# A change to a kernel

A Trainium2 kernel in raw Bass for eight cores. Each change is traced through the code before it is run; then its result is given, and at the end why.

## The inputs

From the reference program:

~~~python
kernel_name = 'mk_conv_seq_d1_conv_nchw512_aa349c'
_drawn_inputs = setup_inputs
def setup_inputs(seed: int = 0):
    np.random.seed(seed)
    _w = jnp.asarray
    def _rec_inputs():
        import jax
        import jax.numpy as jnp
        _gk = jax.random.key(seed)
        x = -0.000125 + 0.9999 * jax.random.normal(jax.random.fold_in(_gk, 1), (4, 512, 128, 128), jnp.float32)
        return x
    x = _rec_inputs()
    def _L0_conv_setup():
        import jax, jax.numpy as jnp
        import numpy as np
        DIM = 512
        NB = 8
        BS = DIM // NB
        MODES = (64, 33)
        LAM = 0.01
        B, H, W = (4, 128, 128)
        def _complex_linear(zr, zi, wr, wi, br, bi):
            yr = jnp.einsum('bhwni,nij->bhwnj', zr, wr) - jnp.einsum('bhwni,nij->bhwnj', zi, wi) + br
            yi = jnp.einsum('bhwni,nij->bhwnj', zr, wi) + jnp.einsum('bhwni,nij->bhwnj', zi, wr) + bi
            return (yr, yi)
        def _softshrink(y, lam):
            return jnp.sign(y) * jnp.maximum(jnp.abs(y) - lam, 0.0)
        key = jax.random.key(seed)
        ks = jax.random.split(key, 10)
        f32 = jnp.float32
        return {'x': jax.random.normal(ks[0], (B, DIM, H, W), dtype=f32), 'w1_real': jax.random.normal(ks[1], (NB, BS, BS), dtype=f32) * 0.02, 'w1_imag': jax.random.normal(ks[2], (NB, BS, BS), dtype=f32) * 0.02, 'b1_real': jax.random.normal(ks[3], (NB, BS), dtype=f32) * 0.02, 'b1_imag': jax.random.normal(ks[4], (NB, BS), dtype=f32) * 0.02, 'w2_real': jax.random.normal(ks[5], (NB, BS, BS), dtype=f32) * 0.02, 'w2_imag': jax.random.normal(ks[6], (NB, BS, BS), dtype=f32) * 0.02, 'b2_real': jax.random.normal(ks[7], (NB, BS), dtype=f32) * 0.02, 'b2_imag': jax.random.normal(ks[8], (NB, BS), dtype=f32) * 0.02, 'fuse_w': jax.random.normal(ks[9], (DIM, DIM), dtype=f32) * 0.02}
    _L0_conv_all = _L0_conv_setup()
    _L0_conv_in = {k: v for k, v in _L0_conv_all.items() if k in ('w1_real', 'w1_imag', 'b1_real', 'b1_imag', 'w2_real', 'w2_imag', 'b2_real', 'b2_imag', 'fuse_w', )}
    del _L0_conv_all
    return {
        "x": x,
        "L0_conv_w1_real": _L0_conv_in["w1_real"],
        "L0_conv_w1_imag": _L0_conv_in["w1_imag"],
        "L0_conv_b1_real": _L0_conv_in["b1_real"],
        "L0_conv_b1_imag": _L0_conv_in["b1_imag"],
        "L0_conv_w2_real": _L0_conv_in["w2_real"],
        "L0_conv_w2_imag": _L0_conv_in["w2_imag"],
        "L0_conv_b2_real": _L0_conv_in["b2_real"],
        "L0_conv_b2_imag": _L0_conv_in["b2_imag"],
        "L0_conv_fuse_w": _L0_conv_in["fuse_w"],
    }
def setup_inputs(seed=0):
    import zlib
    import numpy as np
    out = dict(_drawn_inputs(seed))
    spreads = {}
    factors = {'L0_conv_w1_real': 8.0,
     'L0_conv_w1_imag': 8.0,
     'L0_conv_b1_real': 8.0,
     'L0_conv_b1_imag': 8.0,
     'L0_conv_w2_real': 8.0,
     'L0_conv_w2_imag': 8.0,
     'L0_conv_b2_real': 8.0,
     'L0_conv_b2_imag': 8.0}
    for name, (base, spread) in spreads.items():
        noise = np.random.default_rng([zlib.crc32(name.encode()), seed]).standard_normal(out[name].shape)
        drawn = base * np.exp(spread * noise) if base else spread * noise
        out[name] = jnp.asarray(drawn.astype(out[name].dtype))
    for name, factor in factors.items():
        out[name] = (out[name] * factor).astype(out[name].dtype)
    return out
~~~

## The kernel

This version passes the check below.

~~~python
from contextlib import ExitStack
import concourse.bass as bass
from concourse import mybir
B, C, H, W = 4, 512, 128, 128
NB, BS = 8, 64
KH, KW = 64, 33
LAM = 0.01
P = 128
CORES = 8
CB = C // P
HO = H * B // CORES
R2 = 2 * KW
SN = 96
NCONST = R2 + 5 * P
FIRST = CB - 1
XC = 16
XB = 4
X_CHUNKS = P // XC
S1_C = 8
S1_JOBS = P // S1_C
S2_JOBS = (KW + 7) // 8
LN = 352
L_JOBS = KH * KW // LN
T_JOBS = 5
KN = KW - 1
I1_KW = 4
I1_JOBS = KN // (2 * I1_KW)
EB = 2
MLP_ORDER = (("s2", 0), ("z", 0), ("s2", 1), ("z", 1), ("l1", 0), ("s2", 2), ("z", 2), ("l1", 1), ("l2", 0), ("s2", 3), ("z", 3),
             ("l1", 2), ("s2", 4), ("z", 4), ("l2", 1), ("l1", 3), ("z", 5), ("l2", 2), ("l1", 4), ("l2", 3), ("l1", 5),
             ("t", 0), ("t", 1), ("l2", 4), ("l2", 5))
I2_BEFORE = (("l1", 2), ("l2", 2), ("l2", 3))
ETB = 3
TH = 4
TP = TH * W
TILES = HO // TH
AHEAD = [(0, k) for k in range(FIRST)] + [(1, 0), (1, 1), (0, CB - 1), (1, 2)]
PIECES = AHEAD + [(m, k) for m in range(TILES) for k in range(CB) if (m, k) not in AHEAD]
TURN = {piece: n for n, piece in enumerate(PIECES)}
def forward_jobs():
    last = CB - 1
    jobs = [("s1", j, 0) for j in range(S1_JOBS)]
    def last_rows_back(cb):
        return [("i1", 3, cb), ("i0", 0, cb)]
    for cb in range(CB):
        next_s1 = iter([("s1", j, cb + 1) for j in range(S1_JOBS)] if cb < last else [])
        def some_s1(n=1):
            return [job for _, job in zip(range(n), next_s1)]
        for stage, j in MLP_ORDER:
            if cb == last and (stage, j) in I2_BEFORE:
                jobs.append(("i2", I2_BEFORE.index((stage, j)), cb))
            if (stage, j) == ("s2", 0) or stage in ("l1", "l2"):
                jobs += some_s1()
            jobs.append((stage, j, cb))
            if cb == last and (stage, j) == ("s2", 0):
                jobs += last_rows_back(cb - 1)
        if cb < last:
            jobs += [("i1", 0, cb)] + some_s1() + [("i1", 1, cb), ("t", 2, cb), ("t", 3, cb), ("t", 4, cb)]
            jobs += some_s1(S1_JOBS) + [("i1", 2, cb)] + (last_rows_back(cb) if cb < last - 1 else [])
        else:
            jobs += [("i1", 0, cb), ("i1", 1, cb), ("t", 2, cb), ("t", 3, cb), ("t", 4, cb), ("i1", 2, cb)] + last_rows_back(cb)
            jobs += [("mix", 0, cb)] + [("i2", j, cb) for j in range(FIRST, len(AHEAD))] + [("mix", 1, cb)]
    return jobs
def slots():
    free, slot_of, before, user = [0, 1, 2, 3], [], [], {}
    for n, (stage, _, _) in enumerate(JOBS):
        if stage == "z":
            slot_of.append(None)
            before.append(None)
            continue
        slot = free.pop(0)
        if stage != "mix":
            free.append(slot)
        slot_of.append(slot)
        before.append(user.get(slot))
        user[slot] = n
    return slot_of, before, free
JOBS = forward_jobs()
SLOT, BEFORE, I2_SLOTS = slots()
DONE = {job: n + 1 for n, job in enumerate(job for job in JOBS if job[0] != "z")}
def spectral_mix(nc, xw, xp, mlp, bias, fuse_t, const, out, spill):
    fp32 = mybir.dt.float32
    fp32r = mybir.dt.float32r
    ALU = mybir.AluOpType
    ACT = mybir.ActivationFunctionType
    spill_store = spill.rearrange("h (r m) c -> (h r) m c", r=2)
    spill_load = spill.rearrange("h m c -> m h c")
    with ExitStack() as ctx:
        def sb(name, shape, dt=fp32):
            return ctx.enter_context(nc.sbuf_tensor(name, shape, dt))
        def sem(name):
            return ctx.enter_context(nc.semaphore(name))
        cst = sb("cst", [P, NCONST])
        f_w = cst[:, 0:SN]
        f_hr, f_hi, g_h, g_w, ident = [cst[:, R2 + P * n:R2 + P * (n + 1)] for n in range(5)]
        g_parts = sb("g_parts", [P, 2, W], fp32r)
        fuse_raw = sb("fuse_raw", [P, CB, C])
        fuse_hi = sb("fuse_hi", [P, CB, C], fp32r)
        fuse_lo = sb("fuse_lo", [P, CB, C], fp32r)
        mlp_w = sb("mlp_w", [P, 4, P])
        mlp_hi = sb("mlp_hi", [P, 4, P], fp32r)
        mlp_lo = sb("mlp_lo", [P, 4, P], fp32r)
        mlp_b = sb("mlp_b", [P, 4])
        shrink_b = sb("shrink_b", [P, 2, 2])
        zero = sb("zero", [P, 4, BS])
        xbuf = sb("xbuf", [P, XB, XC * H])
        xc = xbuf[:, :, :].rearrange("p n (c h) -> p n c h", h=H)
        xt = xbuf[:, :, :].rearrange("p n (k q) -> p n k q", k=CB)
        modes = sb("modes", [P, 2, KW * KH])
        modes_k = modes[:, :, :].rearrange("p g (m k) -> p g m k", k=KH)
        hid_hi = sb("hid_hi", [P, 2, 2, LN], fp32r)
        hid_lo = sb("hid_lo", [P, 2, 2, LN], fp32r)
        shrunk = sb("shrunk", [P, 2, 2, 2, LN])
        with nc.sbuf_tensor("V", [P, KW, P], fp32) as V:
            pass
        z_hi = sb("z_hi", [P, 2, 2, LN], fp32r)
        z_lo = sb("z_lo", [P, 2, 2, LN], fp32r)
        hid = sb("hid", [P, 2, 2, LN])
        E_hi = sb("E_hi", [P, EB, 2 * I1_KW, P], fp32r)
        E_lo = sb("E_lo", [P, EB, 2 * I1_KW, P], fp32r)
        e0 = sb("e0", [P, CB, HO])
        with nc.sbuf_tensor("Bw", [P, 2, R2, P], fp32) as Bw:
            pass
        et, u_hi, u_lo = [], [], []
        for m in range(2):
            et.append(sb(f"et{m}", [P, TH, C], fp32r))
        u_hi.append(sb("u_hi0", [P, CB, TP], fp32r))
        u_lo.append(sb("u_lo0", [P, CB, TP], fp32r))
        sb("Bw_rest0", [P, P * R2 - 2 * (TH * C + CB * TP)])
        et.append(sb("et2", [P, TH, C], fp32r))
        u_hi.append(sb("u_hi1", [P, CB, TP], fp32r))
        u_lo.append(sb("u_lo1", [P, CB, TP], fp32r))
        ot_even = sb("ot_even", [P, CB, TP])
        sb("Bw_rest1", [P, P * R2 - TH * C - 3 * CB * TP])
        modes_flat = modes[:, :, :].rearrange("p g n -> p (g n)")
        u_odd, ot_odd = [modes_flat[:, n * CB * TP:(n + 1) * CB * TP].rearrange("p (k q) -> p k q", q=TP) for n in range(2)]
        u = [fuse_raw[:, :, :], u_odd]
        ot = [ot_even[:, :, :], ot_odd]
        ps = ctx.enter_context(nc.psum_tensor("ps", [P, 8, 512], fp32))
        def bank(n, half):
            return ps[:, 2 * SLOT[n] + half, :]
        def s1_out(n, half):
            return bank(n, half)[:, 0:4 * SN].rearrange("p (c m) -> p m c", m=SN)[:, 0:R2, :]
        def slot(n, p0):
            return ps[p0:p0 + 64, 2 * SLOT[n]:2 * SLOT[n] + 2, :].rearrange("p a n -> p (a n)")
        def i2_out(m, k):
            turn = TURN[m, k]
            slot = SLOT[JOBS.index(("i2", turn, CB - 1))] if turn < len(AHEAD) else I2_SLOTS[(turn - len(AHEAD)) % 2]
            return ps[:, 2 * slot:2 * slot + 2, :].rearrange("p a n -> p (a n)").rearrange("p (h g w) -> p h g w", g=2, w=W)
        def mix_out(o):
            return bank(JOBS.index(("mix", o // 2, CB - 1)), o % 2)
        f_w_in, const_in, g_hi_ready, g_ready = sem("f_w_in"), sem("const_in"), sem("g_hi_ready"), sem("g_ready")
        fuse_in, fuse_hi_ready, fuse_lo_ready = sem("fuse_in"), sem("fuse_hi_ready"), sem("fuse_lo_ready")
        zeroed, w_in, b_in, wneg_ready = sem("zeroed"), sem("w_in"), sem("b_in"), sem("wneg_ready")
        whi_ready, wlo_ready, negb_ready, shrink_b_ready = sem("whi_ready"), sem("wlo_ready"), sem("negb_ready"), sem("shrink_b_ready")
        x_first_in = sem("x_first_in")
        x_in = [sem(f"x_in{n}") for n in range(XB)]
        job_done = sem("job_done")
        PER = {"b_act": S1_JOBS, "b_dve": S1_JOBS, "z_act": S2_JOBS, "z_dve": S2_JOBS, "h_act": L_JOBS, "y_act": L_JOBS,
               "v_act": T_JOBS - 1, "v_dve": T_JOBS, "e0_act": 1, "e_act": I1_JOBS, "e_dve": I1_JOBS, "u_ready": 0}
        evac = {n: sem(n) for n in PER}
        zhi_ready, zlo_ready, hhi_ready, hlo_ready = sem("zhi_ready"), sem("zlo_ready"), sem("hhi_ready"), sem("hlo_ready")
        pos_ready, d_ready = sem("pos_ready"), sem("d_ready")
        SPILLS = 2 * 16
        spilled = [sem(f"spilled{n}") for n in range(EB)]
        head_spilled = sem("head_spilled")
        et_in = [sem(f"et_in{n}") for n in range(ETB)]
        et_first_in = [sem(f"et_first_in{n}") for n in range(2)]
        i2_done, mix_done = sem("i2_done"), sem("mix_done")
        ux_ready, u_ready, uhi_ready, ulo_ready = sem("ux_ready"), evac["u_ready"], sem("uhi_ready"), sem("ulo_ready")
        out_ready = sem("out_ready")
        stored = [sem(f"stored{n}") for n in range(2)]
        block = ctx.enter_context(nc.Block())
        def spilled_modes(eng, s):
            eng.wait_ge(spilled[s % EB], (s // EB + 1) * SPILLS)
        def spilled_blocks(eng, blocks):
            for s in range(blocks * I1_JOBS - EB, blocks * I1_JOBS):
                spilled_modes(eng, s)
        def tile_in(eng, m):
            eng.wait_ge(x_in[m % XB], (CB * X_CHUNKS // XB + m // XB + 1) * 16)
        @block.sync
        def _(sp):
            sp.dma_start(cst[:, 0:SN], const[:, 0:SN]).then_inc(f_w_in, 16)
            for half in range(2):
                part = slice(half * S1_C * H, (half + 1) * S1_C * H)
                sp.dma_start(xbuf[:, 0, part], xw[0, :, part]).then_inc(x_in[0] if half else x_first_in, 16)
            def spill_modes(cb, j, rows, done):
                s = cb * I1_JOBS + j
                for part, (E, ready) in enumerate(((E_hi, "e_act"), (E_lo, "e_dve"))):
                    sp.wait_ge(evac[ready], s + 1)
                    m, p0, p1 = part * KN + 2 * I1_KW * j, 2 * rows.start, 2 * rows.stop
                    sp.dma_start(spill_store[p0:p1, m:m + 2 * I1_KW, cb * P:(cb + 1) * P],
                                 E[p0:p1, s % EB, :, :].bitcast(fp32)).then_inc(done, 16)
            def load_chunk(q):
                sp.dma_start(xbuf[:, q % XB, :], xw[q, :, :]).then_inc(x_in[q % XB], 16)
            def load_tile(m):
                sp.dma_start(xbuf[:, m % XB, :], xp[m, :, :]).then_inc(x_in[m % XB], 16)
            load_chunk(1)
            sp.dma_start(cst[:, SN:NCONST], const[:, SN:NCONST]).then_inc(const_in, 16)
            for q in range(2, XB):
                load_chunk(q)
            for stage, j, cb in JOBS:
                q = cb * X_CHUNKS + ((j + 1) * S1_C - 1) // XC + XB
                if stage == "s1" and (j + 1) * S1_C % XC == 0 and q < CB * X_CHUNKS:
                    sp.wait_ge(job_done, DONE[stage, j, cb])
                    load_chunk(q)
                    if q == 2 * X_CHUNKS:
                        sp.dma_start(fuse_raw[:, :, :], fuse_t.rearrange("(k c) o -> c k o", c=P)).then_inc(fuse_in, 16)
                elif stage == "i1" and cb < FIRST:
                    spill_modes(cb, j, range(HO), spilled[j % EB])
                if (stage, j, cb) == ("s1", S1_JOBS - 1, CB - 1):
                    sp.wait_ge(job_done, DONE[stage, j, cb])
                    for m in range(XB):
                        load_tile(m)
            sp.wait_ge(job_done, DONE["s2", S2_JOBS - 1, CB - 2])
            spilled_blocks(sp, FIRST)
            for m in range(2):
                sp.dma_start(et[m][:, :, 0:FIRST * P].bitcast(fp32), spill_load[:, m * TH:(m + 1) * TH, 0:FIRST * P]).then_inc(et_first_in[m], 16)
            head, tail = range(2 * TH), range(2 * TH, HO)
            for j in range(I1_JOBS):
                if j < I1_JOBS - EB:
                    spill_modes(CB - 1, j, range(HO), spilled[j % EB])
                else:
                    spill_modes(CB - 1, j, head, head_spilled)
            spilled_modes(sp, CB * I1_JOBS - EB - 1)
            spilled_modes(sp, CB * I1_JOBS - EB - 2)
            sp.wait_ge(head_spilled, EB * SPILLS)
            for m in range(2):
                sp.dma_start(et[m][:, :, FIRST * P:C].bitcast(fp32), spill_load[:, m * TH:(m + 1) * TH, FIRST * P:C]).then_inc(et_in[m], 16)
            for j in range(I1_JOBS - EB, I1_JOBS):
                spill_modes(CB - 1, j, tail, spilled[j % EB])
            spilled_blocks(sp, CB)
            def store(m, k0, k1):
                sp.wait_ge(out_ready, m * CB + k1)
                sp.dma_start(out[m, :, k0 * TP:k1 * TP], ot[m % 2][:, k0:k1, :].rearrange("p k q -> p (k q)")).then_inc(stored[m % 2], 16)
            for m in range(2, TILES):
                if m == ETB:
                    sp.wait_ge(job_done, DONE["i2", TURN[0, CB - 1], CB - 1])
                elif m > ETB:
                    sp.wait_ge(i2_done, TURN[m - ETB, CB - 1] + 1 - len(AHEAD))
                sp.dma_start(et[m % ETB][:, :, :].bitcast(fp32), spill_load[:, m * TH:(m + 1) * TH, :]).then_inc(et_in[m % ETB], 16)
                if m >= XB:
                    store(m - XB, 0, CB)
                    load_tile(m)
            for m in range(TILES - XB, TILES - 1):
                store(m, 0, CB)
            for k in range(CB):
                store(TILES - 1, k, k + 1)
            for n in range(2):
                sp.wait_ge(stored[n], (TILES // 2 + (n == (TILES - 1) % 2) * (CB - 1)) * 16)
        @block.tensor
        def _(pe):
            mm = nc.tensor.matmul
            def taken(stage, j, cb):
                n = j + 1
                counts = {"s1": {"b_act": n, "b_dve": n}, "s2": {"z_act": n, "z_dve": n}, "l1": {"h_act": n}, "l2": {"y_act": n},
                          "t": {"v_act": min(n, T_JOBS - 1), "v_dve": n}, "i0": {"e0_act": n}, "i1": {"e_dve": n}, "i2": {"u_ready": n}, "mix": {}}[stage]
                return {name: cb * PER[name] + v for name, v in counts.items()}
            def inverse_w(m, k):
                turn = TURN[m, k]
                if turn == 0:
                    pe.wait_ge(g_ready, 1)
                if m < 2 and k < FIRST:
                    pe.wait_ge(et_first_in[m], 16)
                else:
                    pe.wait_ge(et_in[m % ETB], (m // ETB + 1) * 16)
                if turn >= len(AHEAD) + 2:
                    pe.wait_ge(u_ready, turn - 1)
                for h in range(TH):
                    last = mm(i2_out(m, k)[:, h, :, :], et[m % ETB][:, h, k * P:(k + 1) * P], g_parts[:, :, :], start=True, stop=True)
                return last
            def mix(m, o, k):
                w_hi, w_lo = fuse_hi[:, k, o * P:(o + 1) * P], fuse_lo[:, k, o * P:(o + 1) * P]
                mm(mix_out(o), w_hi, u_hi[m % 2][:, k, :], start=(k == 0), stop=False)
                mm(mix_out(o), w_hi, u_lo[m % 2][:, k, :], start=False, stop=False)
                return mm(mix_out(o), w_lo, u_hi[m % 2][:, k, :], start=False, stop=(k == CB - 1))
            def parts_ready(m, k):
                pe.wait_ge(uhi_ready, TURN[m, k] + 1)
                pe.wait_ge(ulo_ready, TURN[m, k] + 1)
            def forward_job(n, stage, j, cb):
                def wait_for(inputs):
                    before = taken(*JOBS[BEFORE[n]]) if BEFORE[n] is not None else {}
                    for name in {**before, **inputs}:
                        pe.wait_ge(evac[name], max(before.get(name, 0), inputs.get(name, 0)))
                if stage == "s1":
                    wait_for({})
                    q, c0 = cb * X_CHUNKS + j * S1_C // XC, j * S1_C % XC
                    if q == 0 and c0 == 0:
                        pe.wait_ge(x_first_in, 16)
                    elif q == 0 or c0 == 0:
                        pe.wait_ge(x_in[q % XB], (q // XB + 1) * 16)
                    for i in range(S1_C):
                        last = mm(bank(n, i // 4)[:, (i % 4) * SN:(i % 4 + 1) * SN], xc[:, q % XB, c0 + i, :], f_w, start=True, stop=True)
                elif stage == "s2":
                    wait_for(taken("s1", S1_JOBS - 1, cb))
                    if j == 0 and cb == 0:
                        pe.wait_ge(const_in, 16)
                    for i in range(min(8, KW - 8 * j)):
                        kw = 8 * j + i
                        o = bank(n, i // 4)[:, (i % 4) * P:(i % 4 + 1) * P]
                        real_only = kw == KN
                        last = mm(o, Bw[:, cb % 2, kw, :], f_hr, start=True, stop=real_only)
                        if not real_only:
                            last = mm(o, Bw[:, cb % 2, KW + kw, :], f_hi, start=False, stop=True)
                elif stage in ("l1", "l2"):
                    wait_for({})
                    layer, x_hi, x_lo, hi_ready, lo_ready = ((0, z_hi, z_lo, zhi_ready, zlo_ready) if stage == "l1" else
                                                             (2, hid_hi, hid_lo, hhi_ready, hlo_ready))
                    if j == 0:
                        pe.wait_ge(wlo_ready, cb + 1)
                    pe.wait_ge(hi_ready, cb * L_JOBS + j + 1)
                    pe.wait_ge(lo_ready, cb * L_JOBS + j + 1)
                    for i in range(2):
                        o, w_hi, w_lo = bank(n, i)[:, 0:LN], mlp_hi[:, layer + i, :], mlp_lo[:, layer + i, :]
                        mm(o, w_hi, x_hi[:, j % 2, i, :], start=True, stop=False)
                        mm(o, w_hi, x_lo[:, j % 2, i, :], start=False, stop=False)
                        last = mm(o, w_lo, x_hi[:, j % 2, i, :], start=False, stop=True)
                elif stage == "t":
                    wait_for({})
                    if j % 2 == 0:
                        pe.wait_ge(d_ready, cb * L_JOBS - (-min(16 * (j // 2 + 1), KW) * KH // LN))
                    cols = [(j % 2, 16 * (j // 2) + 2 * i) for i in range(8)] if j < T_JOBS - 1 else [(0, KW - 2), (1, KW - 2)]
                    for i, (g, kw) in enumerate(cols):
                        last = nc.tensor.transpose(bank(n, i // 4)[:, (i % 4) * P:(i % 4 + 1) * P],
                                                   modes[:, g, kw * KH:(kw + 2) * KH], ident)
                elif stage == "i0":
                    wait_for(taken("t", T_JOBS - 1, cb))
                    last = mm(bank(n, 0)[:, 0:P], V[:, KN, :], g_h, start=True, stop=True)
                elif stage == "i2":
                    wait_for({})
                    last = inverse_w(*PIECES[j])
                elif stage == "mix":
                    wait_for({})
                    if j == 0:
                        pe.wait_ge(fuse_hi_ready, 1)
                        pe.wait_ge(fuse_lo_ready, 1)
                    for k in range(FIRST):
                        parts_ready(0, k)
                    for o in (2 * j, 2 * j + 1):
                        for k in range(FIRST):
                            last = mix(0, o, k)
                else:
                    kw0 = 2 * I1_KW * j
                    wait_for(taken("t", 2 * (kw0 // 16) + 1, cb))
                    for i in range(2):
                        last = mm(bank(n, i), g_h, V[:, kw0 + i * I1_KW:kw0 + (i + 1) * I1_KW, :], start=True, stop=True)
                last.then_inc(job_done, 1)
            pe.wait_ge(f_w_in, 16)
            for n, job in enumerate(JOBS):
                if job[0] != "z":
                    forward_job(n, *job)
            for slot in I2_SLOTS:
                n = max(n for n in range(len(JOBS)) if SLOT[n] == slot)
                for name, v in taken(*JOBS[n]).items():
                    pe.wait_ge(evac[name], v)
            for m in range(TILES):
                for o in range(CB):
                    if m + 1 < TILES and (m + 1, o) not in AHEAD:
                        inverse_w(m + 1, o).then_inc(i2_done, 1)
                    if m == 0:
                        if o == 0:
                            parts_ready(0, CB - 1)
                        mix(0, o, CB - 1).then_inc(mix_done, 1)
                        continue
                    pe.wait_ge(out_ready, (m - 1) * CB + o + 1)
                    for k in range(CB):
                        if o == 0:
                            parts_ready(m, k)
                        last = mix(m, o, k)
                    last.then_inc(mix_done, 1)
        @block.scalar
        def _(act):
            copy = nc.scalar.activation
            def raise_u(m, k):
                act.wait_ge(u_ready, TURN[m, k] + 1)
                if m >= 2:
                    act.wait_ge(mix_done, (m - 1) * CB)
                copy(u_hi[m % 2][:, k, :], u[m % 2][:, k, :], ACT.Copy).then_inc(uhi_ready, 1)
            def forward_job(n, stage, j, cb):
                if stage in ("z", "mix"):
                    return
                if stage == "i2":
                    if j >= FIRST:
                        raise_u(*PIECES[j])
                    elif j:
                        raise_u(*PIECES[j - 1])
                    return
                act.wait_ge(job_done, DONE[stage, j, cb])
                if stage == "s1":
                    copy(Bw[:, cb % 2, :, S1_C * j:S1_C * j + 4], s1_out(n, 0), ACT.Copy).then_inc(evac["b_act"], 1)
                elif stage == "s2":
                    z = slot(n, 0).rearrange("p (m r h) -> p r m h", r=2, h=KH)
                    m = min(8, KW - 8 * j)
                    copy(modes_k[0:64, 0, 8 * j:8 * j + m, :], z[:, 0, 0:m, :], ACT.Copy)
                    copy(modes_k[64:128, 0, 8 * j:8 * j + m, :], z[:, 1, 0:m, :], ACT.Copy).then_inc(evac["z_act"], 1)
                elif stage == "l1":
                    if j >= 2:
                        act.wait_ge(hlo_ready, cb * L_JOBS + j - 1)
                    copy(hid[:, j % 2, 0, :], bank(n, 0)[:, 0:LN], ACT.Gelu, bias=mlp_b[:, 0:1])
                    copy(hid[:, j % 2, 1, :], bank(n, 1)[:, 0:LN], ACT.Gelu, bias=mlp_b[:, 1:2]).then_inc(evac["h_act"], 1)
                    act.wait_ge(evac["h_act"], cb * L_JOBS + j + 1)
                    copy(hid_hi[:, j % 2, :, :], hid[:, j % 2, :, :], ACT.Copy).then_inc(hhi_ready, 1)
                elif stage == "l2":
                    step = cb * L_JOBS + j
                    if step >= 2:
                        act.wait_ge(d_ready, step - 1)
                    if j == 0:
                        act.wait_ge(shrink_b_ready, cb + 1)
                    for sign in range(2):
                        for i in range(2):
                            last = copy(shrunk[:, j % 2, sign, i, :], bank(n, i)[:, 0:LN], ACT.Relu, scale=1.0 - 2 * sign,
                                        bias=shrink_b[:, sign, i:i + 1])
                    last.then_inc(evac["y_act"], 1)
                elif stage == "t":
                    if j < T_JOBS - 1:
                        m, c = 16 * (j // 2), BS * (j % 2)
                        d = slot(n, 0).rearrange("p (i r c) -> p i r c", r=2, c=BS)
                        copy(V[0:64, m:m + 16:2, c:c + BS], d[:, :, 0, :], ACT.Copy)
                        copy(V[64:128, m:m + 16:2, c:c + BS], d[:, :, 1, :], ACT.Copy).then_inc(evac["v_act"], 1)
                elif stage == "i0":
                    copy(e0[:, cb, :], bank(n, 0)[:, 0:P:2], ACT.Copy, scale=1.0 / W).then_inc(evac["e0_act"], 1)
                else:
                    s = cb * I1_JOBS + j
                    if s >= EB:
                        spilled_modes(act, s - EB)
                    both = ps[:, 2 * SLOT[n]:2 * SLOT[n] + 2, :].rearrange("p a (m c) -> p (a m) c", c=P)
                    copy(E_hi[:, s % EB, :, :], both, ACT.Copy).then_inc(evac["e_act"], 1)
                    if (j, cb) == (2, CB - 1):
                        raise_u(0, FIRST - 1)
            for n, job in enumerate(JOBS):
                if job == ("s1", S1_JOBS - 1, 0):
                    act.wait_ge(const_in, 16)
                    copy(g_parts[:, 0, :], g_w, ACT.Copy).then_inc(g_hi_ready, 1)
                if job == ("s2", 0, 2):
                    act.wait_ge(fuse_in, 16)
                    copy(fuse_hi[:, :, :], fuse_raw[:, :, :], ACT.Copy).then_inc(fuse_hi_ready, 1)
                forward_job(n, *job)
            for m, k in PIECES[len(AHEAD):]:
                raise_u(m, k)
        @block.vector
        def _(dve):
            copy = nc.vector.tensor_copy
            def form_u(m, k, ahead=False):
                s = TURN[m, k]
                if ahead:
                    dve.wait_ge(job_done, DONE["i2", s, CB - 1])
                else:
                    dve.wait_ge(i2_done, s + 1 - len(AHEAD))
                if s == 0:
                    dve.wait_ge(fuse_lo_ready, 1)
                if k == 0:
                    tile_in(dve, m)
                if (m, k) in ((0, 0), (0, FIRST)):
                    dve.wait_ge(evac["e0_act"], CB if k else FIRST)
                if m >= 2:
                    dve.wait_ge(uhi_ready, TURN[m - 2, k] + 1)
                    dve.wait_ge(ulo_ready, TURN[m - 2, k] + 1)
                rows = u[m % 2][:, k, :].rearrange("p (h w) -> p h w", w=W)
                x_in_tile = xt[:, m % XB, k, :].rearrange("p (h w) -> p h w", w=W)
                for h in range(TH):
                    last = nc.vector.scalar_tensor_tensor(rows[:, h, :], i2_out(m, k)[:, h, 0, :], e0[:, k, m * TH + h:m * TH + h + 1],
                                                          x_in_tile[:, h, :], ALU.add, ALU.add)
                last.then_inc(ux_ready, 1)
                dve.wait_ge(ux_ready, s + 1)
                nc.vector.tensor_tensor(rows, i2_out(m, k)[:, :, 1, :], rows, ALU.add).then_inc(u_ready, 1)
            def raise_z(j, cb):
                dve.wait_ge(evac["z_act"], cb * S2_JOBS + ((j + 1) * LN - 1) // KH // 8 + 1)
                dve.wait_ge(evac["z_dve"], cb * S2_JOBS + ((j + 1) * LN - 1) // KH // 8 + 1)
                copy(z_hi[:, j % 2, :, :], modes[:, :, j * LN:(j + 1) * LN]).then_inc(zhi_ready, 1)
            def forward_job(n, stage, j, cb):
                if stage in ("i0", "mix"):
                    return
                if stage == "z":
                    raise_z(j, cb)
                    return
                if stage == "i2":
                    form_u(*PIECES[j], ahead=True)
                    return
                if stage == "l1":
                    dve.wait_ge(hhi_ready, cb * L_JOBS + j + 1)
                    nc.vector.tensor_tensor(hid_lo[:, j % 2, :, :], hid[:, j % 2, :, :], hid_hi[:, j % 2, :, :].bitcast(fp32),
                                            ALU.subtract).then_inc(hlo_ready, 1)
                    return
                if stage == "l2":
                    step = cb * L_JOBS + j
                    dve.wait_ge(evac["y_act"], step + 1)
                    z = modes[:, :, j * LN:(j + 1) * LN]
                    nc.vector.tensor_tensor(z, shrunk[:, j % 2, 0, :, :], z, ALU.subtract).then_inc(pos_ready, 1)
                    dve.wait_ge(pos_ready, step + 1)
                    nc.vector.tensor_tensor(z, z, shrunk[:, j % 2, 1, :, :], ALU.subtract).then_inc(d_ready, 1)
                    return
                if stage == "i1":
                    s = cb * I1_JOBS + j
                    dve.wait_ge(evac["e_act"], s + 1)
                    if s >= EB:
                        spilled_modes(dve, s - EB)
                    both = ps[:, 2 * SLOT[n]:2 * SLOT[n] + 2, :].rearrange("p a (m c) -> p (a m) c", c=P)
                    nc.vector.tensor_tensor(E_lo[:, s % EB, :, :], both, E_hi[:, s % EB, :, :].bitcast(fp32),
                                            ALU.subtract).then_inc(evac["e_dve"], 1)
                    return
                dve.wait_ge(job_done, DONE[stage, j, cb])
                if stage == "s1":
                    copy(Bw[:, cb % 2, :, S1_C * j + 4:S1_C * j + 8], s1_out(n, 1)).then_inc(evac["b_dve"], 1)
                elif stage == "s2":
                    z = slot(n, 64).rearrange("p (m r h) -> p r m h", r=2, h=KH)
                    m = min(8, KW - 8 * j)
                    copy(modes_k[0:64, 1, 8 * j:8 * j + m, :], z[:, 0, 0:m, :])
                    copy(modes_k[64:128, 1, 8 * j:8 * j + m, :], z[:, 1, 0:m, :]).then_inc(evac["z_dve"], 1)
                else:
                    d = slot(n, 64).rearrange("p (i r c) -> p i r c", r=2, c=BS)
                    if j < T_JOBS - 1:
                        m, c = 16 * (j // 2), BS * (j % 2)
                        copy(V[0:64, m + 1:m + 16:2, c:c + BS], d[:, :, 0, :])
                        copy(V[64:128, m + 1:m + 16:2, c:c + BS], d[:, :, 1, :]).then_inc(evac["v_dve"], 1)
                    else:
                        v = V[:, KW - 1, :].rearrange("p (i c) -> p i c", c=BS)
                        copy(v[0:64], d[:, 0:2, 0, :])
                        copy(v[64:128], d[:, 0:2, 1, :]).then_inc(evac["v_dve"], 1)
            for n, job in enumerate(JOBS):
                if job == ("s2", 0, 0):
                    dve.wait_ge(g_hi_ready, 1)
                    nc.vector.tensor_tensor(g_parts[:, 1, :], g_w, g_parts[:, 0, :].bitcast(fp32), ALU.subtract).then_inc(g_ready, 1)
                if job == ("l1", 0, 2):
                    dve.wait_ge(fuse_hi_ready, 1)
                    nc.vector.tensor_tensor(fuse_lo[:, :, :], fuse_raw[:, :, :], fuse_hi[:, :, :].bitcast(fp32),
                                            ALU.subtract).then_inc(fuse_lo_ready, 1)
                forward_job(n, *job)
            def finish(m, o):
                if m >= 2 and o == 0:
                    dve.wait_ge(stored[m % 2], m // 2 * 16)
                dve.wait_ge(mix_done, m * CB + o + 1)
                nc.vector.tensor_tensor(ot[m % 2][:, o, :], mix_out(o), xt[:, m % XB, o, :], ALU.add).then_inc(out_ready, 1)
            for m in range(TILES):
                for k in range(CB):
                    if m + 1 < TILES and (m + 1, k) not in AHEAD:
                        form_u(m + 1, k)
                    if k:
                        finish(m, k - 1)
                finish(m, CB - 1)
        @block.gpsimd
        def _(pool):
            nc.gpsimd.memset(zero[:, :, :], 0.0).then_inc(zeroed, 1)
            pool.wait_ge(zeroed, 1)
            def load_mlp(cb):
                if cb:
                    pool.wait_ge(wlo_ready, cb)
                pool.dma_start(mlp_w[:, :, :], mlp[cb, :, :, :]).then_inc(w_in, 16)
                pool.wait_ge(w_in, cb * 16 + 16)
                if cb:
                    pool.wait_ge(zlo_ready, cb * L_JOBS)
                nc.gpsimd.tensor_tensor(mlp_w[64:128, :, 0:BS], zero[64:128, :, :], mlp_w[64:128, :, 0:BS],
                                        ALU.subtract).then_inc(wneg_ready, 1)
                if cb:
                    pool.wait_ge(evac["y_act"], cb * L_JOBS)
                pool.dma_start(mlp_b[:, :], bias[cb, :, :]).then_inc(b_in, 16)
                pool.wait_ge(wneg_ready, cb + 1)
                nc.gpsimd.tensor_copy(mlp_hi[:, :, :], mlp_w[:, :, :]).then_inc(whi_ready, 1)
                pool.wait_ge(whi_ready, cb + 1)
                nc.gpsimd.tensor_tensor(mlp_lo[:, :, :], mlp_w[:, :, :], mlp_hi[:, :, :].bitcast(fp32), ALU.subtract).then_inc(wlo_ready, 1)
                pool.wait_ge(b_in, cb * 16 + 16)
                nc.gpsimd.tensor_tensor(shrink_b[:, 1, :], zero[:, 0, 0:2], mlp_b[:, 2:4], ALU.subtract).then_inc(negb_ready, 1)
                nc.gpsimd.tensor_scalar(shrink_b[:, 0, :], mlp_b[:, 2:4], LAM, None, ALU.subtract)
                pool.wait_ge(negb_ready, cb + 1)
                nc.gpsimd.tensor_scalar(shrink_b[:, 1, :], shrink_b[:, 1, :], LAM, None, ALU.subtract).then_inc(shrink_b_ready, 1)
            def lower_z(j, cb):
                pool.wait_ge(zhi_ready, cb * L_JOBS + j + 1)
                nc.gpsimd.tensor_tensor(z_lo[:, j % 2, :, :], modes[:, :, j * LN:(j + 1) * LN], z_hi[:, j % 2, :, :].bitcast(fp32),
                                        ALU.subtract).then_inc(zlo_ready, 1)
            for cb in range(CB):
                load_mlp(cb)
                for j in range(L_JOBS):
                    lower_z(j, cb)
            for m, k in PIECES:
                pool.wait_ge(uhi_ready, TURN[m, k] + 1)
                if m >= 2:
                    pool.wait_ge(mix_done, (m - 1) * CB)
                nc.gpsimd.tensor_tensor(u_lo[m % 2][:, k, :], u[m % 2][:, k, :], u_hi[m % 2][:, k, :].bitcast(fp32),
                                        ALU.subtract).then_inc(ulo_ready, 1)
def transform_tables(shift):
    import numpy as np
    rows = (np.arange(H) + shift) % H
    t = 2 * np.pi * np.outer(rows, np.arange(KH)) / H
    f = 2 * np.pi * np.outer(np.arange(W), np.roll(np.arange(KW), -1)) / W
    back_h = t[0:HO].T
    back_w = f[:, :KN].T
    g_h = np.stack([np.concatenate([np.cos(back_h), -np.sin(back_h)], 0), np.concatenate([np.sin(back_h), np.cos(back_h)], 0)], 2)
    g_w = np.concatenate([np.cos(back_w), np.cos(back_w), -np.sin(back_w), -np.sin(back_w)], 0) * 2 / H
    parts = [np.concatenate([np.cos(f), -np.sin(f)], 1) / W,
             np.concatenate([np.cos(t), -np.sin(t)], 1), np.concatenate([np.sin(t), np.cos(t)], 1),
             g_h.reshape(P, P), g_w, np.eye(P)]
    return np.concatenate(parts, 1).astype(np.float32)
def kernel(x, L0_conv_w1_real, L0_conv_w1_imag, L0_conv_b1_real, L0_conv_b1_imag,
           L0_conv_w2_real, L0_conv_w2_imag, L0_conv_b2_real, L0_conv_b2_imag, L0_conv_fuse_w):
    import numpy as np
    import concourse.bacc as bacc
    from concourse.bass_utils import run_bass_kernel_spmd
    def stacked(wr, wi):
        wr, wi = np.asarray(wr), np.asarray(wi)
        return np.concatenate([np.concatenate([wr, wi], 2), np.concatenate([wi, wr], 2)], 1)
    layers = [stacked(L0_conv_w1_real, L0_conv_w1_imag), stacked(L0_conv_w2_real, L0_conv_w2_imag)]
    mlp = np.stack([w.reshape(CB, 2, P, P) for w in layers], 1).transpose(0, 3, 1, 2, 4).reshape(CB, P, 4, P)
    biases = [np.concatenate([np.asarray(r), np.asarray(i)], 1) for r, i in
              ((L0_conv_b1_real, L0_conv_b1_imag), (L0_conv_b2_real, L0_conv_b2_imag))]
    bias = np.stack([v.reshape(CB, 2, P) for v in biases], 1).transpose(0, 3, 1, 2).reshape(CB, P, 4)
    shared = {"mlp": np.ascontiguousarray(mlp), "bias": np.ascontiguousarray(bias),
              "fuse_t": np.ascontiguousarray(np.asarray(L0_conv_fuse_w).T)}
    x = np.asarray(x)
    in_maps = []
    for core in range(CORES):
        image, shift = core // 2, core % 2 * HO
        rolled = np.concatenate([x[image][:, shift:], x[image][:, :shift]], 1)
        xw = rolled.reshape(CB * X_CHUNKS, XC, H, W).transpose(0, 3, 1, 2).reshape(CB * X_CHUNKS, W, XC * H)
        xp = rolled[:, 0:HO].reshape(CB, P, TILES, TP).transpose(2, 1, 0, 3).reshape(TILES, P, CB * TP)
        in_maps.append({"xw": np.ascontiguousarray(xw), "xp": np.ascontiguousarray(xp), **shared, "const": transform_tables(shift)})
    nc = bacc.Bacc("TRN2", target_bir_lowering=False, num_devices=CORES)
    aps = [nc.dram_tensor(n, a.shape, mybir.dt.float32, kind="ExternalInput").ap() for n, a in in_maps[0].items()]
    out = nc.dram_tensor("out", (TILES, P, CB * TP), mybir.dt.float32, kind="ExternalOutput").ap()
    spill = nc.dram_tensor("spill", (HO, 4 * KN, C), mybir.dt.float32, kind="Internal").ap()
    spectral_mix(nc, *aps, out, spill)
    r = run_bass_kernel_spmd(nc, in_maps, core_ids=list(range(CORES)))
    halves = [r.results[core]["out"].reshape(TILES, P, CB, TP).transpose(2, 1, 0, 3).reshape(C, HO, W) for core in range(CORES)]
    return np.stack([np.concatenate(halves[2 * b:2 * b + 2], 1) for b in range(B)])
~~~

## The check

Each version is built for the chip and then run in the instruction-level simulator with its race detector on. The run must end, and the outputs must be finite and agree with the reference within bounds. A version can fail by a data race, a semaphore race, a deadlock, NaN or inf, wrong values, a read of memory that it has not written, or a refusal by the build. The simulator fills memory that was never written with NaN and refuses most reads of bytes that still belong to an earlier tile.

## Change 1, to the kernel above

~~~diff
--- before.py
+++ after.py
@@ -26,8 +26,8 @@
 I1_KW = 4
 I1_JOBS = KN // (2 * I1_KW)
 EB = 2
-MLP_ORDER = (("s2", 0), ("z", 0), ("s2", 1), ("z", 1), ("l1", 0), ("s2", 2), ("z", 2), ("l1", 1), ("l2", 0), ("s2", 3), ("z", 3),
-             ("l1", 2), ("s2", 4), ("z", 4), ("l2", 1), ("l1", 3), ("z", 5), ("l2", 2), ("l1", 4), ("l2", 3), ("l1", 5),
+MLP_ORDER = (("s2", 0), ("s2", 1), ("l1", 0), ("s2", 2), ("l1", 1), ("l2", 0), ("s2", 3),
+             ("l1", 2), ("s2", 4), ("l2", 1), ("l1", 3), ("l2", 2), ("l1", 4), ("l2", 3), ("l1", 5),
              ("t", 0), ("t", 1), ("l2", 4), ("l2", 5))
 I2_BEFORE = (("l1", 2), ("l2", 2), ("l2", 3))
 ETB = 3
@@ -64,10 +64,6 @@
 def slots():
     free, slot_of, before, user = [0, 1, 2, 3], [], [], {}
     for n, (stage, _, _) in enumerate(JOBS):
-        if stage == "z":
-            slot_of.append(None)
-            before.append(None)
-            continue
         slot = free.pop(0)
         if stage != "mix":
             free.append(slot)
@@ -77,7 +73,7 @@
     return slot_of, before, free
 JOBS = forward_jobs()
 SLOT, BEFORE, I2_SLOTS = slots()
-DONE = {job: n + 1 for n, job in enumerate(job for job in JOBS if job[0] != "z")}
+DONE = {job: n + 1 for n, job in enumerate(JOBS)}
 def spectral_mix(nc, xw, xp, mlp, bias, fuse_t, const, out, spill):
     fp32 = mybir.dt.float32
     fp32r = mybir.dt.float32r
@@ -97,9 +93,7 @@
         fuse_raw = sb("fuse_raw", [P, CB, C])
         fuse_hi = sb("fuse_hi", [P, CB, C], fp32r)
         fuse_lo = sb("fuse_lo", [P, CB, C], fp32r)
-        mlp_w = sb("mlp_w", [P, 4, P])
-        mlp_hi = sb("mlp_hi", [P, 4, P], fp32r)
-        mlp_lo = sb("mlp_lo", [P, 4, P], fp32r)
+        mlp_w = sb("mlp_w", [P, 2, 4, P])
         mlp_b = sb("mlp_b", [P, 4])
         shrink_b = sb("shrink_b", [P, 2, 2])
         zero = sb("zero", [P, 4, BS])
@@ -108,13 +102,9 @@
         xt = xbuf[:, :, :].rearrange("p n (k q) -> p n k q", k=CB)
         modes = sb("modes", [P, 2, KW * KH])
         modes_k = modes[:, :, :].rearrange("p g (m k) -> p g m k", k=KH)
-        hid_hi = sb("hid_hi", [P, 2, 2, LN], fp32r)
-        hid_lo = sb("hid_lo", [P, 2, 2, LN], fp32r)
         shrunk = sb("shrunk", [P, 2, 2, 2, LN])
         with nc.sbuf_tensor("V", [P, KW, P], fp32) as V:
             pass
-        z_hi = sb("z_hi", [P, 2, 2, LN], fp32r)
-        z_lo = sb("z_lo", [P, 2, 2, LN], fp32r)
         hid = sb("hid", [P, 2, 2, LN])
         E_hi = sb("E_hi", [P, EB, 2 * I1_KW, P], fp32r)
         E_lo = sb("E_lo", [P, EB, 2 * I1_KW, P], fp32r)
@@ -152,14 +142,13 @@
         f_w_in, const_in, g_hi_ready, g_ready = sem("f_w_in"), sem("const_in"), sem("g_hi_ready"), sem("g_ready")
         fuse_in, fuse_hi_ready, fuse_lo_ready = sem("fuse_in"), sem("fuse_hi_ready"), sem("fuse_lo_ready")
         zeroed, w_in, b_in, wneg_ready = sem("zeroed"), sem("w_in"), sem("b_in"), sem("wneg_ready")
-        whi_ready, wlo_ready, negb_ready, shrink_b_ready = sem("whi_ready"), sem("wlo_ready"), sem("negb_ready"), sem("shrink_b_ready")
+        negb_ready, shrink_b_ready = sem("negb_ready"), sem("shrink_b_ready")
         x_first_in = sem("x_first_in")
         x_in = [sem(f"x_in{n}") for n in range(XB)]
         job_done = sem("job_done")
         PER = {"b_act": S1_JOBS, "b_dve": S1_JOBS, "z_act": S2_JOBS, "z_dve": S2_JOBS, "h_act": L_JOBS, "y_act": L_JOBS,
                "v_act": T_JOBS - 1, "v_dve": T_JOBS, "e0_act": 1, "e_act": I1_JOBS, "e_dve": I1_JOBS, "u_ready": 0}
         evac = {n: sem(n) for n in PER}
-        zhi_ready, zlo_ready, hhi_ready, hlo_ready = sem("zhi_ready"), sem("zlo_ready"), sem("hhi_ready"), sem("hlo_ready")
         pos_ready, d_ready = sem("pos_ready"), sem("d_ready")
         SPILLS = 2 * 16
         spilled = [sem(f"spilled{n}") for n in range(EB)]
@@ -303,18 +292,16 @@
                         if not real_only:
                             last = mm(o, Bw[:, cb % 2, KW + kw, :], f_hi, start=False, stop=True)
                 elif stage in ("l1", "l2"):
-                    wait_for({})
-                    layer, x_hi, x_lo, hi_ready, lo_ready = ((0, z_hi, z_lo, zhi_ready, zlo_ready) if stage == "l1" else
-                                                             (2, hid_hi, hid_lo, hhi_ready, hlo_ready))
+                    if stage == "l1":
+                        layer, src = 0, modes[:, :, j * LN:(j + 1) * LN]
+                        wait_for(taken("s2", ((j + 1) * LN - 1) // KH // 8, cb))
+                    else:
+                        layer, src = 2, hid[:, j % 2, :, :]
+                        wait_for(taken("l1", j, cb))
                     if j == 0:
-                        pe.wait_ge(wlo_ready, cb + 1)
-                    pe.wait_ge(hi_ready, cb * L_JOBS + j + 1)
-                    pe.wait_ge(lo_ready, cb * L_JOBS + j + 1)
+                        pe.wait_ge(wneg_ready, cb + 1)
                     for i in range(2):
-                        o, w_hi, w_lo = bank(n, i)[:, 0:LN], mlp_hi[:, layer + i, :], mlp_lo[:, layer + i, :]
-                        mm(o, w_hi, x_hi[:, j % 2, i, :], start=True, stop=False)
-                        mm(o, w_hi, x_lo[:, j % 2, i, :], start=False, stop=False)
-                        last = mm(o, w_lo, x_hi[:, j % 2, i, :], start=False, stop=True)
+                        last = mm(bank(n, i)[:, 0:LN], mlp_w[:, cb % 2, layer + i, :], src[:, i, :], start=True, stop=True)
                 elif stage == "t":
                     wait_for({})
                     if j % 2 == 0:
@@ -347,8 +334,7 @@
                 last.then_inc(job_done, 1)
             pe.wait_ge(f_w_in, 16)
             for n, job in enumerate(JOBS):
-                if job[0] != "z":
-                    forward_job(n, *job)
+                forward_job(n, *job)
             for slot in I2_SLOTS:
                 n = max(n for n in range(len(JOBS)) if SLOT[n] == slot)
                 for name, v in taken(*JOBS[n]).items():
@@ -377,7 +363,7 @@
                     act.wait_ge(mix_done, (m - 1) * CB)
                 copy(u_hi[m % 2][:, k, :], u[m % 2][:, k, :], ACT.Copy).then_inc(uhi_ready, 1)
             def forward_job(n, stage, j, cb):
-                if stage in ("z", "mix"):
+                if stage == "mix":
                     return
                 if stage == "i2":
                     if j >= FIRST:
@@ -394,12 +380,8 @@
                     copy(modes_k[0:64, 0, 8 * j:8 * j + m, :], z[:, 0, 0:m, :], ACT.Copy)
                     copy(modes_k[64:128, 0, 8 * j:8 * j + m, :], z[:, 1, 0:m, :], ACT.Copy).then_inc(evac["z_act"], 1)
                 elif stage == "l1":
-                    if j >= 2:
-                        act.wait_ge(hlo_ready, cb * L_JOBS + j - 1)
                     copy(hid[:, j % 2, 0, :], bank(n, 0)[:, 0:LN], ACT.Gelu, bias=mlp_b[:, 0:1])
                     copy(hid[:, j % 2, 1, :], bank(n, 1)[:, 0:LN], ACT.Gelu, bias=mlp_b[:, 1:2]).then_inc(evac["h_act"], 1)
-                    act.wait_ge(evac["h_act"], cb * L_JOBS + j + 1)
-                    copy(hid_hi[:, j % 2, :, :], hid[:, j % 2, :, :], ACT.Copy).then_inc(hhi_ready, 1)
                 elif stage == "l2":
                     step = cb * L_JOBS + j
                     if step >= 2:
@@ -463,23 +445,11 @@
                 last.then_inc(ux_ready, 1)
                 dve.wait_ge(ux_ready, s + 1)
                 nc.vector.tensor_tensor(rows, i2_out(m, k)[:, :, 1, :], rows, ALU.add).then_inc(u_ready, 1)
-            def raise_z(j, cb):
-                dve.wait_ge(evac["z_act"], cb * S2_JOBS + ((j + 1) * LN - 1) // KH // 8 + 1)
-                dve.wait_ge(evac["z_dve"], cb * S2_JOBS + ((j + 1) * LN - 1) // KH // 8 + 1)
-                copy(z_hi[:, j % 2, :, :], modes[:, :, j * LN:(j + 1) * LN]).then_inc(zhi_ready, 1)
             def forward_job(n, stage, j, cb):
-                if stage in ("i0", "mix"):
-                    return
-                if stage == "z":
-                    raise_z(j, cb)
+                if stage in ("i0", "mix", "l1"):
                     return
                 if stage == "i2":
                     form_u(*PIECES[j], ahead=True)
-                    return
-                if stage == "l1":
-                    dve.wait_ge(hhi_ready, cb * L_JOBS + j + 1)
-                    nc.vector.tensor_tensor(hid_lo[:, j % 2, :, :], hid[:, j % 2, :, :], hid_hi[:, j % 2, :, :].bitcast(fp32),
-                                            ALU.subtract).then_inc(hlo_ready, 1)
                     return
                 if stage == "l2":
                     step = cb * L_JOBS + j
@@ -542,34 +512,26 @@
             nc.gpsimd.memset(zero[:, :, :], 0.0).then_inc(zeroed, 1)
             pool.wait_ge(zeroed, 1)
             def load_mlp(cb):
-                if cb:
-                    pool.wait_ge(wlo_ready, cb)
-                pool.dma_start(mlp_w[:, :, :], mlp[cb, :, :, :]).then_inc(w_in, 16)
+                w = mlp_w[:, cb % 2, :, :]
+                if cb >= 2:
+                    pool.wait_ge(evac["y_act"], (cb - 1) * L_JOBS)
+                pool.dma_start(w, mlp[cb, :, :, :]).then_inc(w_in, 16)
                 pool.wait_ge(w_in, cb * 16 + 16)
                 if cb:
-                    pool.wait_ge(zlo_ready, cb * L_JOBS)
-                nc.gpsimd.tensor_tensor(mlp_w[64:128, :, 0:BS], zero[64:128, :, :], mlp_w[64:128, :, 0:BS],
+                    pool.wait_ge(shrink_b_ready, cb)
+                nc.gpsimd.tensor_tensor(w[64:128, :, 0:BS], zero[64:128, :, :], w[64:128, :, 0:BS],
                                         ALU.subtract).then_inc(wneg_ready, 1)
                 if cb:
                     pool.wait_ge(evac["y_act"], cb * L_JOBS)
                 pool.dma_start(mlp_b[:, :], bias[cb, :, :]).then_inc(b_in, 16)
+                pool.wait_ge(b_in, cb * 16 + 16)
                 pool.wait_ge(wneg_ready, cb + 1)
-                nc.gpsimd.tensor_copy(mlp_hi[:, :, :], mlp_w[:, :, :]).then_inc(whi_ready, 1)
-                pool.wait_ge(whi_ready, cb + 1)
-                nc.gpsimd.tensor_tensor(mlp_lo[:, :, :], mlp_w[:, :, :], mlp_hi[:, :, :].bitcast(fp32), ALU.subtract).then_inc(wlo_ready, 1)
-                pool.wait_ge(b_in, cb * 16 + 16)
                 nc.gpsimd.tensor_tensor(shrink_b[:, 1, :], zero[:, 0, 0:2], mlp_b[:, 2:4], ALU.subtract).then_inc(negb_ready, 1)
                 nc.gpsimd.tensor_scalar(shrink_b[:, 0, :], mlp_b[:, 2:4], LAM, None, ALU.subtract)
                 pool.wait_ge(negb_ready, cb + 1)
                 nc.gpsimd.tensor_scalar(shrink_b[:, 1, :], shrink_b[:, 1, :], LAM, None, ALU.subtract).then_inc(shrink_b_ready, 1)
-            def lower_z(j, cb):
-                pool.wait_ge(zhi_ready, cb * L_JOBS + j + 1)
-                nc.gpsimd.tensor_tensor(z_lo[:, j % 2, :, :], modes[:, :, j * LN:(j + 1) * LN], z_hi[:, j % 2, :, :].bitcast(fp32),
-                                        ALU.subtract).then_inc(zlo_ready, 1)
             for cb in range(CB):
                 load_mlp(cb)
-                for j in range(L_JOBS):
-                    lower_z(j, cb)
             for m, k in PIECES:
                 pool.wait_ge(uhi_ready, TURN[m, k] + 1)
                 if m >= 2:
~~~

### Trace

1. The diff in order.
- `MLP_ORDER`: the six "z" entries go. `slots()` and `DONE` lose their z exception. PSUM slots and `job_done` numbers are touched.
- SBUF: `mlp_w` becomes `[P, 2, 4, P]`. `mlp_hi`, `mlp_lo`, `hid_hi`, `hid_lo`, `z_hi` and `z_lo` go. The last two stood right after the released `V`.
- Semaphores `whi/wlo/zhi/zlo/hhi/hlo_ready` go.
- Tensor engine: l1 and l2 become one fp32 matmul per bank, reading `modes` or `hid` directly. They wait on `taken("s2", ...)` or `taken("l1", ...)`, and on `wneg_ready` at j = 0.
- Scalar engine: l1 loses the `hlo_ready` wait and the `hid_hi` copy.
- Vector engine: `raise_z` and the `hid_lo` subtract go.
- GpSimd: `load_mlp` alternates two weight buffers and has new waits; `lower_z` goes.

2. Slots and counts. The old code gave z no slot and no `DONE` number, so dropping z leaves both sequences as they were. `("l1", 0, 2)`, `("s2", 0, 0)` and `("s2", 0, 2)` remain in `JOBS`, so the `g_parts` and `fuse` hooks still run. Numbering holds.

3. Operands. `mlp_w[:, cb % 2, layer + i, :]` is 128x128 fp32, and the moving operand is 352 fp32 columns. The output is 1408 bytes, inside one 2048-byte bank. Stage s1 already pairs fp32 with fp32. Both operands are legal. SBUF use falls: six tensors leave and `mlp_w` grows by 2048 bytes.

4. Is `modes` complete when l1 reads it? For j = 0, `(352-1)//64//8` = 0, so z_act and z_dve reach 1: kw 0..7 written, kw 0..5 needed. For j = 2, `1055//64//8` = 2, giving counts 3, and s2(2) precedes it. For j = 5, `2111//64//8` = 4, giving 5 of 5. The in-place vector writes of l2 j follow `y_act`, which follows l2 j on the tensor engine and therefore l1 j. Closed.

5. Is `hid` overwritten by l1 j before l2 j-2 reads it? The tensor order is l1 0, l1 1, l2 0, l1 2, l2 1, l1 3, l2 2, l1 4, l2 3, l1 5. The scalar engine writes `hid` for j = 2 only after `job_done` of l1 2. The Trainium skill's TensorE page says matmuls start and complete in program order, so l2 0 has finished reading. The removed `hlo_ready` wait was not needed for this reuse.

6. The weight buffers. At cb = 1 the load fills half 1, which nobody has used. At cb = 2 it fills half 0 after `y_act >= 6`, when every l2 of cb 0 has been read. At cb = 3 the wait is 12. The sign flip waits for `w_in`, and the tensor engine waits for `wneg_ready >= cb+1`. No cycle appears: y_act of cb-1 does not depend on the load of cb+1.

7. The bias. Who ordered `mlp_b` before the Gelu? The reader is `copy(hid[:, j % 2, 0, :], bank(n, 0)[:, 0:LN], ACT.Gelu, bias=mlp_b[:, 0:1])`, whose only remaining wait is `job_done` of l1 j. The writer is `pool.dma_start(mlp_b[:, :], bias[cb, :, :]).then_inc(b_in, 16)`. In the old code, l1 0 on the tensor engine waited for `zlo_ready`. That came from `lower_z`, issued after all of `load_mlp(cb)`, including `pool.wait_ge(b_in, ...)`. The chain b_in -> zlo_ready -> job_done covered the bias.

8. The new chain at cb = 0: l1 0 waits for z_act 1, z_dve 1 and `wneg_ready >= 1`. The increment of `wneg_ready` sits on the sign flip, which is issued before the `mlp_b` DMA. So `wneg_ready` proves nothing about `b_in`. Does the scalar engine wait elsewhere first? Its `shrink_b_ready` wait stands in l2 j = 0, after l1 0 and l1 1. Its `const_in` wait concerns another buffer. Nothing else in its queue before l1 0 leads back to `b_in`. The bias read at cb = 0 is unordered with the DMA that writes the bytes. In time the DMA may well land first, as eight or more s1 jobs precede l1, but no semaphore states it. The same gap exists at cb = 1..3, where the load also waits for `y_act >= 6*cb` and the flip does not.

9. The overlay of `V`. `V` is opened and released, so later tensors take its bytes. V is 33*128*4 = 16896 bytes. Before: z_hi 5632 + z_lo 5632 + hid 5632 = 16896, an exact cover. After: `hid` lies at 0..5632, `E_hi` (2*8*128*4 = 8192) at 5632..13824, and `E_lo` at 13824..22016. One kw row is 512 bytes, so hid lies on kw 0..10, E_hi on kw 11..26, and E_lo begins at kw 27.

10. Does t 0 hit live `hid`? The order ends `("l1", 5), ("t", 0), ("t", 1), ("l2", 4), ("l2", 5)`. On `job_done` of t 0 the scalar engine writes `V[0:64, 0:16:2, 0:64]`, and at kw 0, 2, 4 these are bytes of `hid[:, 0]` (0..2816). l2 4 reads `hid[:, 0]` later and waits for l1 4's h_act and its slot's previous user. With one s1 between, that user is l1 5, four slots back, again h_act. Nothing orders that V write against this read, and if it lands first the hidden values are lost. Formerly `hid` lay on kw 22..32, which t 0 and t 1 do not write.

11. `E_hi` against `V`. i1 0 is evacuated into `E_hi[:, 0]`, bytes 5632..9728, which is kw 11..18. i1 1 reads kw 8..15 and waits only for t 3's or t 1's copies and its slot, not for that evacuation. i1 1 can therefore read V while E_hi is written over it. This is a second overlay conflict, and it would also spoil the numbers.

12. The remaining waits. `shrink_b` is rewritten only after `y_act >= 6*cb`, and its reader waits for `shrink_b_ready`. `u_hi`, `u_lo` and the store paths are untouched.

13. Weighing. The fault met first is the missing order on `mlp_b` at l1 0 of cb 0, present on every schedule because no semaphore path exists. Next comes t 0 against `hid`, then E against V. These overlays would also give wrong values, but the race detector should report unordered accesses first. No deadlock or build refusal was found. The forecast is a data race.

Verdict before the run: it fails with a data race (chance of passing: 2 in 100).

### Result

The version failed with a data race.

~~~text
RaceCondition: Single-core race (core 0)
READ(mlp_b) without proper synchronization with prior op WRITE(mlp_b) that updates b_in to 16, but this READ only waited on b_in >= 0. The prior op is SDMA packets on SWDGE queue 0 (qPoolDynamic) engines 0,1,2,3,4,5,6,7,8,9,10,11,12,13,14,15 (#1 on engine 0).
Prior Instruction I-4942 :  PL DMACopy out=[dt.float32@mlp_b_set:[[4, 128], [1, 4]]] in=[dt.float32@bias_set:[[4, 128], [1, 4]]] queue=qPoolDynamic mode=Copy oob_is_err=True cce_op=AluOpType.bypass single_packet=False ant_dge_precooked=False  update:S[b_in]+=16
Current Instruction I-3163 : ACT Activation wait:S[job_done]>=21 out=[dt.float32@hid_set:[[1408, 128], [1, 352]]] in=[dt.float32@ps_set:[[4096, 128], [1, 352]], dt.float32@mlp_b_set:[[4, 128], [1, 1]], 1, 0] func=ActivationFunctionType.Gelu 
  Fil
~~~

## Trying a fix

Steps 7 and 8 found it: the READ(mlp_b) is the Gelu activation I-3163, waiting only for job_done>=21, and the WRITE is bias DMA I-4942, updating b_in to 16. Scalar needs its own b_in wait. Steps 9 to 11 name the overlays, which a spacer before hid mends.

~~~diff
--- before.py
+++ after.py
@@ -106,4 +106,5 @@
         with nc.sbuf_tensor("V", [P, KW, P], fp32) as V:
             pass
+        sb("V_rest", [P, KW * P - 2 * 2 * LN])
         hid = sb("hid", [P, 2, 2, LN])
         E_hi = sb("E_hi", [P, EB, 2 * I1_KW, P], fp32r)
@@ -381,4 +382,6 @@
                     copy(modes_k[64:128, 0, 8 * j:8 * j + m, :], z[:, 1, 0:m, :], ACT.Copy).then_inc(evac["z_act"], 1)
                 elif stage == "l1":
+                    if j == 0:
+                        act.wait_ge(b_in, (cb + 1) * 16)
                     copy(hid[:, j % 2, 0, :], bank(n, 0)[:, 0:LN], ACT.Gelu, bias=mlp_b[:, 0:1])
                     copy(hid[:, j % 2, 1, :], bank(n, 1)[:, 0:LN], ACT.Gelu, bias=mlp_b[:, 1:2]).then_inc(evac["h_act"], 1)
~~~

The wait counts cb + 1 bias loads; the next load follows y_act of this block, so neither a cycle nor a semaphore race arises. V_rest takes 2816 fp32, 11264 bytes, so hid returns to kw 22..32 and E_hi starts past V. The total stays below the passing kernel's. t 2, the first to write hid's bytes, follows l2 5. The remaining risk is a missed path that the deleted semaphores carried. Chance of passing: 91 in 100.

The patched version passed the check.

The run confirms the two hunks together, not each alone; the patched version was not run on a chip. The `b_in` wait cures the fault by ordering the bias load before its reader, in every `cb`. `V_rest` keeps `hid` off the rows that t 0 and t 1 write. It gives up 11264 bytes that the change had freed; both weight buffers and the single fp32 matmuls stay. The code shows no further place to mend.

## Why change 1 failed

The deciding rule is in the Trainium skill's pages on the architecture and on DMA: engines run in parallel and synchronize only through semaphores, and a DMA's data has landed only at its full count of 16. In the passing kernel `lower_z`, behind GpSimd's own `b_in` wait, gave that order. A chip has the same gap and could use a stale bias; how often was not run.

The trace in hindsight. Steps 7 and 8 decided it: the lost `zlo_ready` path and the flip issued before the bias DMA.

Step 11 is false in "waits only for t 3's or t 1's copies": for j = 1, `2 * (kw0 // 16) + 1` with kw0 = 8 gives 1, so t 1 only. Its conflict stands, since `E_hi[:, 0]` covers kw 11..18 and i1 1 reads kw 8..15.

The overlay of steps 9 to 11 was reported by no run, since the bias race ended the first one. The patched version lacks it: `V_rest` takes (4224 - 1408) * 4 = 11264 bytes, so `hid` is back on kw 22..32 and `E_hi` starts at 16896, past V.

To carry over. When a change removes a stage whose semaphore was raised late in another engine's queue, list every earlier wait in that queue it carried, here the one on the bias DMA. When tensors placed over a released buffer are removed, recompute the offsets of those that follow.
